# A change to a kernel

A Trainium2 kernel in Tile for eight cores. Each change is traced through the code before it is run; then its result is given, and at the end why.

## The inputs

From the reference program:

~~~python
kernel_name = 'mk_adaln_ffn_d1_seqx_r4_e3c43f'
~~~

The reference program's inputs, by name, type and shape, before any split over the cores:

~~~text
x: bfloat16 [16, 256, 512]
cond_2048: bfloat16 [16, 512]
L0_cond_W_emb: bfloat16 [512, 1024]
L0_cond_b_emb: bfloat16 [1024]
L0_cond_g_norm: bfloat16 [512]
L0_cond_W_qkv: bfloat16 [512, 1536]
L0_cond_g_q: bfloat16 [32]
L0_cond_g_k: bfloat16 [32]
L0_cond_W_out: bfloat16 [512, 512]
L0_ffn_w_fc: bfloat16 [2048, 512]
L0_ffn_w_proj: bfloat16 [512, 2048]
~~~

## The kernel

This version passes the check below.

~~~python
import ml_dtypes
import numpy as np
from concourse import mybir
import concourse.bass as bass
from concourse.libnrt import ArmIdentity
from concourse.kernels.custom_comms.operand import get_peer_info
BF = mybir.dt.bfloat16
F32 = mybir.dt.float32
ALU = mybir.AluOpType
ACT = mybir.ActivationFunctionType
AX = mybir.AxisListType
ALL8 = ("core_a", "core_b", "hbm")
GROUPS = [list(range(8))]
EPS = 1e-6
CLIP = (128.0 - 1e-6) / 128.0
def input_shard_spec():
    return {
        "x": (ALL8, None, None),
        "cond_2048": (ALL8, None),
        "L0_ffn_w_fc": (ALL8, None),
        "L0_ffn_w_proj": (None, ALL8),
    }
def kernel(tc, ins, outs):
    nc = tc.nc
    x_d, cond_d = ins["x"], ins["cond_2048"]
    wemb_d, bemb_d, gn_d = ins["L0_cond_W_emb"], ins["L0_cond_b_emb"], ins["L0_cond_g_norm"]
    wqkv_d, gq_d, gk_d, wout_d = ins["L0_cond_W_qkv"], ins["L0_cond_g_q"], ins["L0_cond_g_k"], ins["L0_cond_W_out"]
    wfc_d, wproj_d = ins["L0_ffn_w_fc"], ins["L0_ffn_w_proj"]
    out_d = outs[0]
    const_np = np.zeros((128, 288), np.float32)
    const_np[:, 0:128] = np.eye(128)
    for p in range(128):
        const_np[p, 128 + p // 32] = 1.0 / 32
        for u in range(4):
            const_np[32 * u + p // 32, 160 + p] = 1.0
    const_d = nc.inline_tensor(const_np.astype(ml_dtypes.bfloat16), name="consts")
    def follow(later, earlier):
        tc.add_manual_dep(later.ins, earlier.ins.name, mybir.DependencyInfo(mybir.DependencyClass.NoSync, mybir.DependencyReason.DATA), reason="issue order")
    with tc.sbuf_pool(name="sb", bufs=1) as sb, tc.sbuf_pool(name="wk", bufs=2) as wk, tc.sbuf_pool(name="w1", bufs=1) as w1, tc.psum_pool(name="ps", bufs=2) as ps:
        with tc.manual_schedule(engines={mybir.EngineType.PE}):
            nc.scalar.preload_act_table_set("natural_log_exp_and_others")
            small = sb.tile([20, 128], BF, name="small")
            gsm = sb.tile([2, 128], BF, name="gsm")
            consts = sb.tile([128, 288], BF, name="consts_sb")
            xt = sb.tile([128, 4, 512], BF, name="xt")
            wemb = sb.tile([128, 4, 1024], BF, name="wemb", tag="early")
            wqkv = sb.tile([128, 4, 1536], BF, name="wqkv")
            wfp = sb.tile([128, 2, 1024], BF, name="wfp")
            wout = sb.tile([128, 4, 512], BF, name="wout")
            wemb_v = wemb_d[:, :].rearrange("(c p) n -> p c n", p=128)
            wqkv_v = wqkv_d[:, :].rearrange("(c p) n -> p c n", p=128)
            x_v = x_d[:, :, :].rearrange("b (t p) d -> p b t d", p=128)
            nc.scalar.dma_start(out=small[0:8, :], in_=cond_d[:, :].rearrange("b (c p) -> (b c) p", p=128))
            nc.scalar.dma_start(out=small[8:16, :], in_=bemb_d[:].rearrange("(c p) -> c p", p=128))
            nc.scalar.dma_start(out=small[16:20, :], in_=gn_d[:].rearrange("(c p) -> c p", p=128))
            nc.sync.dma_start(out=xt[:, 0:2, :], in_=x_v[:, 0])
            nc.sync.dma_start(out=consts[:, 0:128], in_=const_d[:, 0:128])
            nc.sync.dma_start(out=xt[:, 2:4, :], in_=x_v[:, 1])
            nc.sync.dma_start(out=wemb[:, 0:2, :], in_=wemb_v[:, 0:2, :])
            nc.sync.dma_start(out=wemb[:, 2:4, :], in_=wemb_v[:, 2:4, :])
            nc.sync.dma_start(out=gsm[0:1, :].rearrange("o (r d) -> o r d", r=4), in_=gq_d[:].unsqueeze(0).unsqueeze(0).broadcast_to((1, 4, 32)))
            nc.sync.dma_start(out=gsm[1:2, :].rearrange("o (r d) -> o r d", r=4), in_=gk_d[:].unsqueeze(0).unsqueeze(0).broadcast_to((1, 4, 32)))
            nc.sync.dma_start(out=wqkv[:, :, 0:256], in_=wqkv_v[:, :, 0:256])
            nc.sync.dma_start(out=wqkv[:, :, 512:768], in_=wqkv_v[:, :, 512:768])
            nc.sync.dma_start(out=consts[:, 128:288], in_=const_d[:, 128:288])
            nc.sync.dma_start(out=wfp[:, 0, :].rearrange("p (a b) -> p a b", a=2), in_=wfc_d[:, :].rearrange("(a p) d -> p a d", p=128))
            nc.sync.dma_start(out=wfp[:, 1, :].rearrange("p (a b) -> p a b", a=4), in_=wproj_d[:, :].rearrange("(a p) d -> p a d", p=128))
            for col, n in ((1024, 512), (256, 256), (768, 256)):
                nc.sync.dma_start(out=wqkv[:, :, col:col + n], in_=wqkv_v[:, :, col:col + n])
            nc.sync.dma_start(out=wout[:], in_=wout_d[:, :].rearrange("(c p) n -> p c n", p=128))
            ident = consts[:, 0:128]
            blk = consts[:, 128:160]
            sel = consts[:, 160:288]
            ones = sb.tile([128, 512], BF, name="ones")
            nc.vector.memset(ones[:], 1.0)
            onesf = sb.tile([128, 128], F32, name="onesf")
            nc.vector.memset(onesf[:], 1.0)
            epst = sb.tile([128, 1], F32, name="epst")
            nc.vector.memset(epst[:], EPS)
            halfn = sb.tile([128, 4], F32, name="halfn")
            nc.gpsimd.memset(halfn[:], -0.5)
            p_warm = ps.tile([128, 1024], F32, name="p_warm", tag="big")
            def warm(n, src):
                for _ in range(n):
                    nc.tensor.matmul(p_warm[:, 0:256], ones[:, 0:128], src[:, 0:256], start=True, stop=True)
            ssq = sb.tile([128, 4], F32, name="ssq")
            rx = sb.tile([128, 4], F32, name="rx")
            xs = sb.tile([128, 4, 512], BF, name="xs")
            for b in range(2):
                for t in (2 * b, 2 * b + 1):
                    junk = w1.tile([128, 512], BF, name="junk", tag="junk")
                    nc.scalar.activation(junk[:], xt[:, t, :], ACT.Square, accum_out=ssq[:, t:t + 1])
                bs = slice(2 * b, 2 * b + 2)
                nc.scalar.activation(rx[:, bs], ssq[:, bs], ACT.Ln, bias=epst[:], scale=1.0 / 512)
                nc.scalar.activation(rx[:, bs], rx[:, bs], ACT.Exp, scale=-0.5)
                for t in (2 * b, 2 * b + 1):
                    nc.vector.tensor_scalar(xs[:, t, :], xt[:, t, :], rx[:, t:t + 1], None, ALU.mult)
            warm(24, ones)
            p_small = ps.tile([128, 20], BF, name="p_small", tag="sm")
            nc.tensor.transpose(p_small[:], small[0:20, :], ident[0:20, 0:20])
            smT = sb.tile([128, 20], F32, name="smT")
            nc.vector.tensor_copy(smT[:], p_small[:])
            condT = sb.tile([128, 8], BF, name="condT")
            nc.vector.tensor_copy(condT[:], p_small[:, 0:8])
            xm = sb.tile([128, 4, 512], BF, name="xm")
            p_xs = []
            for b in range(2):
                p_x = ps.tile([128, 4, 256], BF, name="p_x", tag="mid")
                for c in range(4):
                    for t in range(2):
                        nc.tensor.transpose(p_x[:, c, t * 128:(t + 1) * 128], xs[:, 2 * b + t, c * 128:(c + 1) * 128], ident)
                p_xs.append(p_x)
            p_ss = ps.tile([128, 8, 2], F32, name="p_ss", tag="sm")
            for j in range(8):
                for c in range(4):
                    nc.tensor.matmul(p_ss[:, j, :], wemb[:, c, j * 128:(j + 1) * 128], condT[:].rearrange("p (b c) -> p c b", b=2)[:, c, :], start=(c == 0), stop=(c == 3))
            ss = sb.tile([128, 8, 2], F32, name="ss")
            nc.vector.tensor_tensor(ss[:], p_ss[:], smT[:, 8:16].unsqueeze(2).broadcast_to((128, 8, 2)), ALU.add)
            aa = sb.tile([128, 4, 2], F32, name="aa")
            nc.vector.scalar_tensor_tensor(aa[:], ss[:, 0:4, :], 1.0, smT[:, 16:20].unsqueeze(2).broadcast_to((128, 4, 2)), ALU.add, ALU.mult)
            warm(14, xs[:, 3, :])
            for b in range(2):
                bt = slice(b * 256, (b + 1) * 256)
                for c in range(4):
                    if c % 2 == 0 or (b, c) == (1, 3):
                        last_v = nc.vector.tensor_scalar(xm[:, c, bt], p_xs[b][:, c, :], aa[:, c, b:b + 1], ss[:, 4 + c, b:b + 1], ALU.mult, ALU.add)
                    else:
                        last_a = nc.scalar.activation(xm[:, c, bt], p_xs[b][:, c, :], ACT.Identity, scale=aa[:, c, b:b + 1], bias=ss[:, 4 + c, b:b + 1])
            p_g = ps.tile([128, 2], BF, name="p_g", tag="sm")
            nc.tensor.transpose(p_g[:], gsm[:], ident[0:2, 0:2])
            gT = sb.tile([128, 2], F32, name="gT")
            nc.vector.tensor_copy(gT[:], p_g[:])
            gqk = sb.tile([128, 1], F32, name="gqk")
            nc.vector.tensor_tensor(gqk[:], gT[:, 0:1], gT[:, 1:2], ALU.mult)
            asum = sb.tile([128, 2], F32, name="asum")
            allsum = sb.tile([1, 8, 2], F32, name="allsum")
            gam = sb.tile([128, 2], F32, name="gam")
            thr = sb.tile([128, 2], F32, name="thr")
            nthr = sb.tile([128, 2], F32, name="nthr")
            wT = sb.tile([128, 2, 1024], BF, name="wT")
            wall = sb.tile([128, 8, 2048], BF, name="wall")
            def w_sum():
                junkw = w1.tile([128, 1024], BF, name="junkw", tag="junk")
                follow(nc.vector.tensor_reduce(asum[:, 0:1], wfp[:, 0, :], AX.X, ALU.add, apply_absolute_value=True), last_v)
                follow(nc.scalar.activation(junkw[:], wfp[:, 1, :], ACT.Abs, accum_out=asum[:, 1:2]), last_a)
                p_as = ps.tile([128, 2], F32, name="p_as", tag="sm")
                nc.tensor.matmul(p_as[:], onesf[:], asum[:], start=True, stop=True)
                mysum = sb.tile([1, 2], F32, name="mysum")
                nc.vector.tensor_copy(mysum[:], p_as[0:1, :])
                with tc.collective(replica_groups=GROUPS, shared_outs=[allsum[:]], sems=1) as cc:
                    (recv,) = cc.sems
                    inc = cc.remote_dma_broadcast_einops(allsum[:], mysum[:], remote_sem=recv, repeat="R p f -> S p R f")
                    cc.wait_inc(recv, inc, acquire=[allsum[:]])
            def w_thr():
                p_gm = ps.tile([128, 8, 2], F32, name="p_gm", tag="sm")
                nc.tensor.matmul(p_gm[:].rearrange("p a b -> p (a b)"), onesf[0:1, :], allsum[:].rearrange("p a b -> p (a b)"), start=True, stop=True)
                gsum = sb.tile([128, 2], F32, name="gsum")
                nc.vector.tensor_reduce(gsum[:], p_gm[:].rearrange("p a b -> p b a"), AX.X, ALU.add)
                nc.vector.tensor_scalar(gam[:], gsum[:], 1.0 / (2048 * 512), None, ALU.mult)
                nc.vector.tensor_scalar(thr[:], gam[:], EPS, 0.5, ALU.add, ALU.mult)
                nc.vector.tensor_scalar(nthr[:], thr[:], -1.0, None, ALU.mult)
            def w_ternary(i):
                eng = nc.vector if i == 0 else nc.gpsimd
                neg = wk.tile([128, 1024], BF, name="neg", tag="hc")
                eng.tensor_scalar(neg[:], wfp[:, i, :], nthr[:, i:i + 1], None, ALU.is_lt)
                pos = wk.tile([128, 1024], BF, name="pos", tag="hh")
                eng.tensor_scalar(pos[:], wfp[:, i, :], thr[:, i:i + 1], None, ALU.is_gt)
                wtn = wk.tile([128, 1024], BF, name="wtn", tag="hT")
                eng.tensor_tensor(wtn[:], pos[:], neg[:], ALU.subtract)
                return wtn
            def w_trans(i, wtn):
                p_w = ps.tile([128, 1024], BF, name="p_w", tag="mid")
                if i == 0:
                    for c in range(4):
                        for a in range(2):
                            nc.tensor.transpose(p_w[:, c * 256 + a * 128:c * 256 + (a + 1) * 128], wtn[:, a * 512 + c * 128:a * 512 + (c + 1) * 128], ident)
                    nc.vector.tensor_copy(wT[:, i, :], p_w[:])
                else:
                    for c in range(2):
                        for a in range(4):
                            nc.tensor.transpose(p_w[:, c * 512 + a * 128:c * 512 + (a + 1) * 128], wtn[:, a * 256 + c * 128:a * 256 + (c + 1) * 128], ident)
                    nc.vector.tensor_copy(wT[:, i, :], p_w[:])
            def w_send():
                with tc.collective(replica_groups=GROUPS, shared_outs=[wall[:]], sems=1) as cc:
                    (recv,) = cc.sems
                    inc = cc.remote_dma_broadcast_einops(wall[:], wT[:].rearrange("p a b -> p (a b)"), remote_sem=recv, repeat="R p f -> S p R f")
                    cc.wait_inc(recv, inc, acquire=[wall[:]])
            qT = sb.tile([128, 4, 512], BF, name="qT")
            kT = sb.tile([128, 4, 512], BF, name="kT")
            vt = sb.tile([128, 4, 512], BF, name="vt")
            oT = sb.tile([128, 4, 512], BF, name="oT")
            def emit_v(t):
                p_v = ps.tile([128, 512], F32, name="p_v", tag="mid")
                for c in range(4):
                    nc.tensor.matmul(p_v[:], xm[:, c, t * 128:(t + 1) * 128], wqkv[:, c, 1024:1536], start=(c == 0), stop=(c == 3))
                if t < 2:
                    nc.scalar.copy(vt[:, t, :], p_v[:])
                else:
                    nc.vector.tensor_copy(vt[:, t, :], p_v[:])
            raws, rss = {}, {}
            def qk_a(g, parts=(0, 1)):
                if 0 in parts:
                    raws[g] = sb.tile([128, 2, 512], BF, name=f"raw{g}"), wk.tile([128, 2, 512], BF, name="sq")
                rw, sq = raws[g]
                if g < 2:
                    p_q = ps.tile([128, 2, 512], F32, name="p_q", tag="big")
                    outs_ = [p_q[:, i, :] for i in range(2)]
                else:
                    outs_ = {i: ps.tile([128, 512], F32, name="p_q1", tag="mid")[:] for i in parts}
                for i in parts:
                    col = i * 512 + g * 128
                    for c in range(4):
                        nc.tensor.matmul(outs_[i], wqkv[:, c, col:col + 128], xm[:, c, :], start=(c == 0), stop=(c == 3))
                if g < 2:
                    if g == 0:
                        nc.scalar.copy(rw[:], p_q[:])
                    else:
                        nc.vector.tensor_copy(rw[:], p_q[:])
                    nc.vector.tensor_tensor(sq[:], rw[:], rw[:], ALU.mult)
                else:
                    for i in parts:
                        if g == 2:
                            nc.scalar.copy(rw[:, i, :], outs_[i])
                        else:
                            nc.vector.tensor_copy(rw[:, i, :], outs_[i])
                        nc.vector.tensor_tensor(sq[:, i, :], rw[:, i, :], rw[:, i, :], ALU.mult)
            def qk_m(gs):
                n = 64 * len(gs)
                p_ms = ps.tile([128, 512], F32, name="p_ms", tag="sm")
                for u in range(2 * len(gs)):
                    nc.tensor.matmul(p_ms[32 * u:32 * u + 32, :], blk, raws[gs[u // 2]][1][:, u % 2, :], start=True, stop=True, tile_position=(0, 32 * u))
                lnm = wk.tile([128, 512], F32, name="lnm", tag="h")
                nc.scalar.activation(lnm[0:n, :], p_ms[0:n, :], ACT.Ln, bias=epst[0:n, :])
                rs = wk.tile([128, 512], BF, name="rs")
                nc.scalar.activation(rs[0:n, :], lnm[0:n, :], ACT.Exp, scale=-0.5)
                for k, g in enumerate(gs):
                    rss[g] = rs, 2 * k
            def qk_b(g):
                rs, u0 = rss[g]
                pbs = [ps.tile([128, 512], F32, name="p_b", tag="mid") for i in range(2)]
                for i in range(2):
                    r = slice(32 * (u0 + i), 32 * (u0 + i) + 32)
                    nc.tensor.matmul(pbs[i][:], sel[r, :], rs[r, :], start=True, stop=True, tile_position=(32 * (u0 + i), 0))
                nc.vector.tensor_tensor(qT[:, g, :], raws[g][0][:, 0, :], pbs[0][:], ALU.mult)
                nc.vector.scalar_tensor_tensor(kT[:, g, :], raws[g][0][:, 1, :], gqk[:], pbs[1][:], ALU.mult, ALU.mult)
            live = {}
            def L(b, g):
                pts = []
                for hp in range(2):
                    p_l = ps.tile([128, 2, 2, 256], F32, name="p_l", tag="big")
                    for j2 in range(2):
                        j = hp * 2 + j2
                        r = slice(32 * j, 32 * j + 32)
                        for kt in range(2):
                            k0 = b * 256 + kt * 128
                            nc.tensor.matmul(p_l[:, j2, kt, :], kT[r, g, k0:k0 + 128], qT[r, g, b * 256:(b + 1) * 256], start=True, stop=True, tile_position=(32 * j, 0))
                    pt = wk.tile([128, 2, 2, 256], BF, name=f"pt{hp}")
                    exp_ops.append(nc.scalar.activation(pt[:], p_l[:], ACT.Exp, scale=32.0 ** -0.5))
                    pts.append(pt)
                live[b, g] = pts
            exp_ops = []
            def P(b, g):
                pts = live.pop((b, g))
                p_o = ps.tile([128, 2, 256], F32, name="p_o", tag="sm")
                for z in range(2):
                    for kt in range(2):
                        for j in range(4):
                            r = slice(32 * j, 32 * j + 32)
                            h = 4 * g + j
                            w = vt[:, 2 * b + kt, h * 32:(h + 1) * 32] if z == 0 else ones[:, 0:32]
                            nc.tensor.matmul(p_o[r, z, :], w, pts[j // 2][:, j % 2, kt, :], start=(kt == 0), stop=(kt == 1), tile_position=(0, 32 * j))
                rec = wk.tile([128, 256], F32, name="rec")
                if (b, g) in ((0, 0), (0, 1), (1, 0)):
                    nc.vector.reciprocal(rec[:], p_o[:, 1, :])
                else:
                    lns = wk.tile([128, 256], F32, name="lns")
                    nc.scalar.activation(lns[:], p_o[:, 1, :], ACT.Ln)
                    exp_ops.append(nc.scalar.activation(rec[:], lns[:], ACT.Exp, scale=-1.0))
                nc.vector.tensor_tensor(oT[:, g, b * 256:(b + 1) * 256], rec[:], p_o[:, 0, :], ALU.mult)
            xhT = sb.tile([128, 4, 512], BF, name="xhT")
            mv1 = sb.tile([128, 4, 2], F32, name="mv1")
            r1 = sb.tile([128, 4], F32, name="r1")
            s1 = sb.tile([128, 4], F32, name="s1")
            xhs = {}
            def absmax(ga):
                nc.vector.tensor_scalar(ga[:, 1:2], ga[:, 3:4], -1.0, ga[:, 2:3], ALU.mult, ALU.max)
                nc.vector.tensor_scalar(ga[:, 0:1], ga[:, 1:2], CLIP, None, ALU.mult)
                nc.vector.tensor_scalar(ga[:, 1:2], ga[:, 1:2], -CLIP, None, ALU.mult)
            def emit_y(t):
                p_y = ps.tile([128, 512], F32, name="p_y", tag="mid")
                for c in range(4):
                    nc.tensor.matmul(p_y[:], oT[:, c, t * 128:(t + 1) * 128], wout[:, c, :], start=(c == 0), stop=False)
                for c in range(4):
                    nc.tensor.matmul(p_y[:, c * 128:(c + 1) * 128], oT[:, c, t * 128:(t + 1) * 128], ident, start=False, stop=(c == 3))
                st = wk.tile([128, 6], F32, name="st")
                nc.vector.bn_stats(st[:], p_y[:])
                nc.vector.bn_aggr(mv1[:, t, :], st[:])
                xc = wk.tile([128, 512], BF, name="xc")
                ga = wk.tile([128, 4], F32, name="ga")
                nc.vector.tensor_scalar(xc[:], p_y[:], mv1[:, t, 0:1], -1e30, ALU.subtract, ALU.max, accum_out=ga[:, 2:3])
                junkm = w1.tile([128, 512], BF, name="junkm", tag="junkm")
                nc.vector.tensor_scalar(junkm[:], xc[:], 1.0, 1e30, ALU.mult, ALU.min, accum_out=ga[:, 3:4])
                absmax(ga)
                xh = wk.tile([128, 512], BF, name="xh")
                nc.vector.tensor_scalar(xh[:], xc[:], ga[:, 0:1], ga[:, 1:2], ALU.min, ALU.max)
                xhs[t] = xh
            def y_trans(t):
                p_t = ps.tile([128, 4, 128], BF, name="p_t", tag="mid")
                for c in range(4):
                    nc.tensor.transpose(p_t[:, c, :], xhs[t][:, c * 128:(c + 1) * 128], ident)
                nc.vector.tensor_copy(xhT[:, :, t * 128:(t + 1) * 128], p_t[:])
                nc.vector.tensor_scalar(r1[:, t:t + 1], mv1[:, t, 1:2], EPS, None, ALU.add)
                nc.gpsimd.tensor_tensor(r1[:, t:t + 1], r1[:, t:t + 1], halfn[:, t:t + 1], ALU.pow)
                nc.vector.tensor_scalar(s1[:, t:t + 1], r1[:, t:t + 1], gam[:, 0:1], None, ALU.mult)
            wfcv = wall[:, :, 0:1024].rearrange("p r (c o) -> p r c o", c=4)
            wprv = wall[:, :, 1024:2048].rearrange("p r (c o) -> p r c o", c=2)
            gat = [sb.tile([128, 8, 512], BF, name=f"gat{t}", tag="early" if t == 3 else f"gat{t}") for t in range(4)]
            res = sb.tile([128, 4, 512], BF, name="res")
            out_v = out_d[:, :, :].rearrange("(r b) (t p) d -> p b t r d", b=2, p=128)
            hst, hhs, hTs, pfs = {}, {}, {}, {}
            def fc(t, half):
                if half == 0:
                    hst[t] = wk.tile([128, 2, 1024], BF, name="h"), wk.tile([128, 2], F32, name="hs")
                h, hs = hst[t]
                p_h = ps.tile([128, 2, 512], F32, name="p_h", tag="big")
                for q in range(2):
                    r = (half * 2 + q) * 2
                    for c in range(4):
                        nc.tensor.matmul(p_h[:, q, :].rearrange("p (a b) -> p a b", a=2), xhT[:, c, t * 128:(t + 1) * 128], wfcv[:, r:r + 2, c, :], start=(c == 0), stop=(c == 3))
                gl = nc.scalar.activation(h[:, half, :], p_h[:].rearrange("p a b -> p (a b)"), ACT.Gelu, scale=s1[:, t:t + 1], accum_out=hs[:, half:half + 1])
                for e in exp_ops[-2:]:
                    follow(gl, e)
                if half == 0:
                    return
                m2 = wk.tile([128, 1], F32, name="m2")
                nc.vector.tensor_scalar(m2[:], hs[:, 0:1], hs[:, 1:2], 1.0 / 2048, ALU.add, ALU.mult)
                hc = wk.tile([128, 2048], BF, name="hc")
                ga = wk.tile([128, 4], F32, name="ga2")
                nc.vector.tensor_scalar(hc[:], h[:].rearrange("p a b -> p (a b)"), m2[:], -1e30, ALU.subtract, ALU.max, accum_out=ga[:, 2:3])
                junkm = w1.tile([128, 2048], BF, name="junkm2", tag="junkm")
                nc.vector.tensor_scalar(junkm[:], hc[:], 1.0, 1e30, ALU.mult, ALU.min, accum_out=ga[:, 3:4])
                absmax(ga)
                hh = wk.tile([128, 2048], BF, name="hh")
                nc.vector.tensor_scalar(hh[:], hc[:], ga[:, 0:1], ga[:, 1:2], ALU.min, ALU.max)
                vs = wk.tile([128, 1], F32, name="vs")
                junk2 = w1.tile([128, 2048], BF, name="junk2", tag="junk")
                nc.scalar.activation(junk2[:], hc[:], ACT.Square, accum_out=vs[:])
                r2 = wk.tile([128, 1], F32, name="r2")
                nc.vector.tensor_scalar(r2[:], vs[:], 1.0 / 2048, EPS, ALU.mult, ALU.add)
                nc.gpsimd.tensor_tensor(r2[:], r2[:], halfn[:, 0:1], ALU.pow)
                s2 = wk.tile([128, 1], F32, name="s2")
                nc.vector.tensor_scalar(s2[:], r2[:], gam[:, 1:2], None, ALU.mult)
                hhs[t] = hh, s2
            def T(t):
                hh, s2 = hhs[t]
                hTs[t] = hT = wk.tile([128, 16, 128], BF, name="hT")
                for q in range(2):
                    p_t = ps.tile([128, 8, 128], BF, name="p_t2", tag="mid")
                    for c in range(8):
                        nc.tensor.transpose(p_t[:, c, :], hh[:, (q * 8 + c) * 128:(q * 8 + c + 1) * 128], ident)
                    nc.scalar.copy(hT[:, q * 8:(q + 1) * 8, :], p_t[:])
            def proj(t, half):
                hh, s2 = hhs[t]
                if half == 0:
                    pfs[t] = ps.tile([128, 512], F32, name="p_f", tag="sm")
                for c in range(8 * half, 8 * half + 8):
                    nc.tensor.matmul(pfs[t][:], hTs[t][:, c, :], wprv[:, c // 2, c % 2, :], start=(c == 0), stop=(c == 15))
                if half == 1:
                    nc.vector.scalar_tensor_tensor(res[:, t, :], pfs[t][:], s2[:], xt[:, t, :], ALU.mult, ALU.add)
                    emit_send(t)
            def emit_send(t):
                recv = box[0].sems[t]
                cc = box[0]
                for arm in tc.SwitchCoreId([mybir.EngineType.Pool, mybir.EngineType.SP], n=128):
                    rank = arm.logical % 8
                    base = arm.logical - rank
                    if rank == 0:
                        total = 0
                        for r in range(1, 8):
                            pr = get_peer_info(_pa_of(base + r), arm.pa)
                            total += bin(pr.peer_dma_mask).count("1")
                        cc.wait_entry_barrier(synchronizes=[gat[t][:]])
                        nc.sync.dma_start(out=out_v[:, t // 2, t % 2, 0, :], in_=res[:, t, :])
                        cc.wait_inc(recv, total, acquire=[gat[t][:]])
                        nc.sync.dma_start(out=out_v[:, t // 2, t % 2, 1:8, :], in_=gat[t][:, 1:8, :])
                    else:
                        peer = get_peer_info(arm.pa, _pa_of(base))
                        cc.remote_dma(gat[t][:, rank], res[:, t, :], remote_sem=recv, pid=peer.peer_pid, routing_id=peer.peer_routing_id, dma_engine_mask=peer.peer_dma_mask)
            box = []
            qk_a(0)
            w_sum()
            qk_a(1)
            qk_m([0])
            emit_v(0)
            qk_m([1])
            qk_b(0)
            emit_v(1)
            L(0, 0)
            qk_b(1)
            w_thr()
            qk_a(2, (0,))
            qk_a(2, (1,))
            wt0 = w_ternary(0)
            wt1 = w_ternary(1)
            L(0, 1)
            qk_a(3, (0,))
            P(0, 0)
            qk_m([2])
            qk_a(3, (1,))
            emit_v(2)
            L(1, 0)
            P(0, 1)
            qk_b(2)
            emit_v(3)
            qk_m([3])
            w_trans(0, wt0)
            L(0, 2)
            P(1, 0)
            qk_b(3)
            w_trans(1, wt1)
            w_send()
            L(0, 3)
            P(0, 2)
            L(1, 1)
            P(0, 3)
            L(1, 2)
            emit_y(0)
            P(1, 1)
            L(1, 3)
            emit_y(1)
            P(1, 2)
            P(1, 3)
            y_trans(0)
            fc(0, 0)
            y_trans(1)
            fc(0, 1)
            emit_y(2)
            emit_y(3)
            fc(1, 0)
            fc(1, 1)
            T(0)
            with tc.collective(replica_groups=GROUPS, shared_outs=[g[:] for g in gat], sems=4) as cc:
                box.append(cc)
                y_trans(2)
                fc(2, 0)
                proj(0, 0)
                proj(0, 1)
                y_trans(3)
                fc(2, 1)
                T(1)
                fc(3, 0)
                proj(1, 0)
                T(2)
                fc(3, 1)
                proj(1, 1)
                proj(2, 0)
                T(3)
                proj(2, 1)
                proj(3, 0)
                proj(3, 1)
_PA = {}
def _pa_of(logical):
    if not _PA:
        for k in range(128):
            a = ArmIdentity(k, n=128)
            _PA[a.logical] = a.pa
    return _PA[logical]
~~~

## The check

Each version is built for the chip and then run in the instruction-level simulator with its race detector on. The run must end, and the outputs must be finite and agree with the reference within bounds. A version can fail by a data race, a semaphore race, a deadlock, NaN or inf, wrong values, a read of memory that it has not written, or a refusal by the build. The simulator fills memory that was never written with NaN and refuses most reads of bytes that still belong to an earlier tile. Tile gives a tile its slot at its first write; tiles of one tag take their slots in the order in which the code first writes them, while other ready work may be reordered; a deadlock over slots is found when the kernel is built.

## Change 1, to the kernel above

~~~diff
--- before.py
+++ after.py
@@ -37,7 +37,7 @@
     def follow(later, earlier):
         tc.add_manual_dep(later.ins, earlier.ins.name, mybir.DependencyInfo(mybir.DependencyClass.NoSync, mybir.DependencyReason.DATA), reason="issue order")
     with tc.sbuf_pool(name="sb", bufs=1) as sb, tc.sbuf_pool(name="wk", bufs=2) as wk, tc.sbuf_pool(name="w1", bufs=1) as w1, tc.psum_pool(name="ps", bufs=2) as ps:
-        with tc.manual_schedule(engines={mybir.EngineType.PE}):
+        with tc.manual_schedule(engines={mybir.EngineType.PE, mybir.EngineType.Activation, mybir.EngineType.DVE}):
             nc.scalar.preload_act_table_set("natural_log_exp_and_others")
             small = sb.tile([20, 128], BF, name="small")
             gsm = sb.tile([2, 128], BF, name="gsm")
@@ -219,10 +219,7 @@
                     nc.vector.tensor_tensor(sq[:], rw[:], rw[:], ALU.mult)
                 else:
                     for i in parts:
-                        if g == 2:
-                            nc.scalar.copy(rw[:, i, :], outs_[i])
-                        else:
-                            nc.vector.tensor_copy(rw[:, i, :], outs_[i])
+                        nc.scalar.copy(rw[:, i, :], outs_[i])
                         nc.vector.tensor_tensor(sq[:, i, :], rw[:, i, :], rw[:, i, :], ALU.mult)
             def qk_m(gs):
                 n = 64 * len(gs)
@@ -270,7 +267,7 @@
                             w = vt[:, 2 * b + kt, h * 32:(h + 1) * 32] if z == 0 else ones[:, 0:32]
                             nc.tensor.matmul(p_o[r, z, :], w, pts[j // 2][:, j % 2, kt, :], start=(kt == 0), stop=(kt == 1), tile_position=(0, 32 * j))
                 rec = wk.tile([128, 256], F32, name="rec")
-                if (b, g) in ((0, 0), (0, 1), (1, 0)):
+                if (b, g) in ((1, 0), (0, 2)):
                     nc.vector.reciprocal(rec[:], p_o[:, 1, :])
                 else:
                     lns = wk.tile([128, 256], F32, name="lns")
@@ -348,7 +345,7 @@
                 r2 = wk.tile([128, 1], F32, name="r2")
                 nc.vector.tensor_scalar(r2[:], vs[:], 1.0 / 2048, EPS, ALU.mult, ALU.add)
                 nc.gpsimd.tensor_tensor(r2[:], r2[:], halfn[:, 0:1], ALU.pow)
-                s2 = wk.tile([128, 1], F32, name="s2")
+                s2 = sb.tile([128, 1], F32, name=f"s2_{t}")
                 nc.vector.tensor_scalar(s2[:], r2[:], gam[:, 1:2], None, ALU.mult)
                 hhs[t] = hh, s2
             def T(t):
@@ -392,29 +389,29 @@
             qk_a(1)
             qk_m([0])
             emit_v(0)
+            qk_b(0)
             qk_m([1])
-            qk_b(0)
             emit_v(1)
             L(0, 0)
             qk_b(1)
             w_thr()
             qk_a(2, (0,))
+            L(0, 1)
             qk_a(2, (1,))
+            wt1 = w_ternary(1)
+            P(0, 0)
             wt0 = w_ternary(0)
-            wt1 = w_ternary(1)
-            L(0, 1)
+            qk_m([2])
             qk_a(3, (0,))
-            P(0, 0)
-            qk_m([2])
+            L(1, 0)
             qk_a(3, (1,))
-            emit_v(2)
-            L(1, 0)
             P(0, 1)
             qk_b(2)
+            emit_v(2)
+            w_trans(0, wt0)
+            qk_m([3])
+            L(0, 2)
             emit_v(3)
-            qk_m([3])
-            w_trans(0, wt0)
-            L(0, 2)
             P(1, 0)
             qk_b(3)
             w_trans(1, wt1)
@@ -424,17 +421,17 @@
             L(1, 1)
             P(0, 3)
             L(1, 2)
+            P(1, 1)
             emit_y(0)
-            P(1, 1)
             L(1, 3)
+            P(1, 2)
             emit_y(1)
-            P(1, 2)
+            y_trans(0)
             P(1, 3)
-            y_trans(0)
             fc(0, 0)
             y_trans(1)
+            emit_y(2)
             fc(0, 1)
-            emit_y(2)
             emit_y(3)
             fc(1, 0)
             fc(1, 1)
@@ -445,9 +442,9 @@
                 fc(2, 0)
                 proj(0, 0)
                 proj(0, 1)
+                T(1)
                 y_trans(3)
                 fc(2, 1)
-                T(1)
                 fc(3, 0)
                 proj(1, 0)
                 T(2)
~~~

### Trace

1. Hunks, in order.
 - `manual_schedule` now lists PE, Activation and DVE, so these queues keep code order.
 - `qk_a`: for g=3 the evacuation of the "mid" tile `p_q1` moves from DVE to ACT.
 - `P`: reciprocal on DVE only for (1,0) and (0,2); the others use Ln and Exp with `lns`.
 - `s2` moves from pool `wk` (2 slots) to `sb` under four names `s2_0..s2_3`.
 - Call list: `qk_b(0)`, `L(0,1)`, the two ternaries, `P(0,0)`, `qk_m([2])`, `L(1,0)`, `emit_v(2)`, `emit_v(3)`, `w_trans(0)`, `qk_m([3])`, `P(1,1)`, `P(1,2)`, `y_trans(0)`, `emit_y(2)` and `T(1)` change places. Tags touched include mid, sm, big, sq, rs, pt0/pt1, hc/hh/hT, xh.

2. Does fixed order on three engines close a cycle? Data edges run from earlier to later code, so only slots can point backward: tile k+2 of a two-slot tag finds a slot free if it is first written after the last access of tile k. Every tag needs that count.

3. `s2` first. In the list, `fc(3, 1)` writes the fourth `s2`, while `proj(1, 1)`, which reads the second, comes after it. With two `wk` slots and DVE in order, that would be a backward edge. The new line `s2 = sb.tile([128, 1], F32, name=f"s2_{t}")` gives each t its own slot, so no wait arises. `proj` reads it through `hhs[t]`, the same object.

4. Tags of `fc`. `hh`: pos1, pos0, hh0..hh3. hh2 in `fc(2,1)` needs hh0, read by `T(0)`, earlier; hh3 in `fc(3,1)` needs hh1, read by `T(1)`, now earlier still. `hT`: wtn1, wtn0, hT0..hT3. hT0 finds a slot free, since wtn0 is read in `w_trans(0)` and wtn1 in `w_trans(1)`, both before the send; hT2 at `T(2)` needs hT0, last read in `proj(0,1)`; hT3 at `T(3)` needs hT1, last read in `proj(1,1)`, two calls earlier. `h` and `hc`: each tile's last reader lies in its own `fc(t,1)`. No backward edge here.

5. Softmax tiles pt0/pt1, two slots each. Live sets: L00, L01 =2; P00 →1; L10 =2; P01; L02 =2; P10; L03 =2; P02; L11 =2; P03; L12 =2; P11; L13 =2; P12; P13 →0. The count never exceeds 2, and each key is in `live` when popped.

6. `sq` and `rs`. sq2 is first written in `qk_a(2,(0,))`, after `qk_m([0])` read sq0; sq3 in `qk_a(3,(0,))`, after `qk_m([1])`. rs2 in `qk_m([2])` follows `qk_b(0)`; rs3 in `qk_m([3])` follows `qk_b(1)`.

7. PSUM: big is 4 KiB × 2, mid and sm 2 KiB × 2 each, eight banks. On mid, `qk_b` opens two and consumes both; `emit_v`, `qk_a`, `w_trans`, `emit_y`, `y_trans` and `T` all drain within the call. On sm only `pfs[t]` outlives a call, from `proj(1,0)` to `proj(1,1)`, with no sm tile between them. In `L`, row tiles j=0,1 write separate banks, because each j2 spans 2×256×4 = 2048 bytes; this meets the Trainium skill's row-tile rule.

8. Does a moved reader precede its writer? `P(0,0)` uses vt[0], vt[1] from `emit_v(0)`, `emit_v(1)`; `P(1,0)` follows `emit_v(2)` and `emit_v(3)`. `L(0,1)` follows `qk_b(1)`, `L(0,2)` follows `qk_b(2)`. `qk_m([2])` has both parts of g=2. `emit_y(0)` needs P(0,0..3), all earlier; `emit_y(2)` follows `P(1,3)`. xh2 in `emit_y(2)` needs `y_trans(0)`; xh3 in `emit_y(3)` needs `y_trans(1)`. Both come first.

9. Ternary swap: Pool writes neg1, pos1, wtn1 first, then DVE the other three, each tag two slots. `thr` and `nthr` come from `w_thr`, above both. `w_trans(0, wt0)` still names the DVE result.

10. Can DVE and Pool wait across cores? `w_thr` stalls DVE for `allsum`, but the send of `mysum` needs only earlier DVE work on each core. `wall` likewise needs `w_trans`, earlier. On rank 0 `emit_send(0)` may hold Pool before later `pow` operations; peers send without waiting for rank 0's later tiles. The internals of `cc` are not printed.

11. Engine legality: `nc.scalar.copy` from PSUM to bf16 SBUF suits ScalarE. `lns` is 1 KiB in a tag that already existed. Ln takes a positive sum of exponentials, so no NaN. Every Exp and Ln stays ahead of `fc(0, 0)`, so both `exp_ops[-2:]` edges point backward in ACT order. Space grows by two tiny tiles.

12. Weighing: the sharpest risk is DVE order against the fourth `s2`, and the `sb.tile` line closes it. The remaining tags and readers all point forward. The forecast is a pass, with residual doubt over collective scheduling beside the ordered queues.

Verdict before the run: it passes the check (chance of passing: 88 in 100).

### Result

The version passed the check.

## Why change 1 passed

A near version deadlocked:

~~~text
concourse.bass_interp.DeadlockException: Deadlock detected!
Tile s2_1330 (needed by I-1331, InstTensorScalarPtr from kernel.py::349) is waiting for a slot of tag 's2' (without tag= or offset=, a tile's tag is its name) of pool 'wk' (bufs=2); all of that tag's slots are held by s2_1258, s2_959.
Tile p_f_1734 (needed by I-1735, InstMatmult from kernel.py::364) is waiting for a slot of tag 'sm' of pool 'ps' (bufs=2); all of that tag's slots are held by p_f_1272, p_f_1518.
If the tiles on a line above must be live at the same time, raise bufs= for their tag or give some of them another tag.
[cut]
~~~

From that version to this one:

~~~diff
--- before.py
+++ after.py
@@ -346,5 +346,5 @@
                 nc.vector.tensor_scalar(r2[:], vs[:], 1.0 / 2048, EPS, ALU.mult, ALU.add)
                 nc.gpsimd.tensor_tensor(r2[:], r2[:], halfn[:, 0:1], ALU.pow)
-                s2 = wk.tile([128, 1], F32, name="s2")
+                s2 = sb.tile([128, 1], F32, name=f"s2_{t}")
                 nc.vector.tensor_scalar(s2[:], r2[:], gam[:, 1:2], None, ALU.mult)
                 hhs[t] = hh, s2
~~~

The easiest break was the fourth `s2`. Hunk 1 puts DVE into `manual_schedule`, so DVE instructions run in code order. The call list has `fc(3, 1)` before `proj(1, 1)`. The first writes the `s2` of t=3; the second holds the last read of the `s2` of t=1, in `scalar_tensor_tensor(res[:, t, :], pfs[t][:], s2[:], ...)`. Both are on DVE.

The near version kept `s2` in `wk` with two slots. Its message has `s2_1330` waiting while `s2_1258` and `s2_959` hold the slots: by code order, likely t=3 waiting on t=2 and t=1. The release of t=1 needs a DVE instruction queued behind the waiting write, which closes the cycle. The `p_f_1734` line likely follows from it: `proj(3, 0)` needs the bank of t=1, whose reader is that same blocked instruction.

`sb.tile([128, 1], F32, name=f"s2_{t}")` gives four names, so four slots, and no write waits. The original kernel had two slots too, but listed only PE in `manual_schedule`, so DVE could run `proj(1, 1)`'s read ahead of the write. The rule, that a tile takes its slot at its first write, comes from the task's statement of Tile; the message confirms the shortage.

On a chip. No chip run of this version is shown, and a pass in the simulator leaves that open.

The trace in hindsight. The forecast was right, by the right cause: step 3 decided it, naming `fc(3, 1)`, `proj(1, 1)` and two `wk` slots, which the near run's message bears out.

Step 7 is false in "from `proj(1,0)` to `proj(1,1)`" as the only span: all four `pfs` outlive their first call, and `pfs[2]` also spans `T(3)`. That call uses mid, so nothing breaks.

Step 10 is false in "needs only earlier DVE work": `mysum` also needs the PE matmul into `p_as` and the ACT `Abs` sum in `asum[:, 1:2]`.

Step 10's Pool doubt rested on unprinted `cc` code. `cc.wait_inc` by default executes nothing and itself holds no engine; what `wait_entry_barrier` does is not printed, but the pass settles that no deadlock arose.

To carry over. To check when a change fixes the order of an engine that both first-writes and last-reads a tile tag: for each tag, at each tile's first write in that order, fewer than bufs earlier tiles of the tag may still have an access to come, across every call that carries the tile.
